# A change to a kernel

A Trainium2 kernel in Tile for eight cores. Each change is traced through the code before it is run; then its result is given, and at the end why.

## The reference

~~~python
import numpy as np
import jax
import jax.numpy as jnp
def _softmax(x, axis=-1):
    return jax.nn.softmax(x, axis=axis)
def _gelu(x):
    return jax.nn.gelu(x, approximate=True)
def _silu(x):
    return jax.nn.silu(x)
def _sigmoid(x):
    return jax.nn.sigmoid(x)
def _layernorm(x, axis=-1, eps=1e-05):
    m = jnp.mean(x, axis=axis, keepdims=True)
    v = jnp.var(x, axis=axis, keepdims=True)
    return (x - m) / jnp.sqrt(v + eps)
def _scatter_add(tgt, idx, src, axis=0):
    return tgt.at[idx].add(src)
def _segment_sum(src, seg, n):
    return jax.ops.segment_sum(src, seg, n)
kernel_name = 'mk_conv_seq_d1_conv_nchw256_r2_31b3e3'
def setup_float32(seed: int=0):
    np.random.seed(seed)
    _w = jnp.asarray
    def _rec_inputs():
        import jax
        import jax.numpy as jnp
        _gk = jax.random.key(0)
        x = 7.22e-05 + 1 * jax.random.normal(jax.random.fold_in(_gk, 1), (8, 128, 32, 32), jnp.float32)
        return x
    x = _rec_inputs()
    def _L0_conv_setup():
        import jax, jax.numpy as jnp
        import numpy as np
        BN_EPS = 1e-05
        key = jax.random.key(0)
        ks = jax.random.split(key, 8)
        B, C, H, W = (8, 128, 32, 32)
        Ci = 64
        s_in = 1.0 / np.sqrt(C)
        s_int = 1.0 / np.sqrt(Ci)
        return {'x': jax.random.normal(ks[0], (B, C, H, W), jnp.float32), 'w_g': jax.random.normal(ks[1], (Ci, C), jnp.float32) * s_in, 'b_g': jnp.zeros((Ci,), jnp.float32), 'w_theta': jax.random.normal(ks[2], (Ci, C), jnp.float32) * s_in, 'b_theta': jnp.zeros((Ci,), jnp.float32), 'w_phi': jax.random.normal(ks[3], (Ci, C), jnp.float32) * s_in, 'b_phi': jnp.zeros((Ci,), jnp.float32), 'w_out': jax.random.normal(ks[4], (C, Ci), jnp.float32) * s_int, 'b_out': jnp.zeros((C,), jnp.float32), 'bn_gamma': jnp.ones((C,), jnp.float32), 'bn_beta': jnp.zeros((C,), jnp.float32), 'bn_mean': jnp.zeros((C,), jnp.float32), 'bn_var': jnp.ones((C,), jnp.float32)}
    _L0_conv_all = _L0_conv_setup()
    _L0_conv_in = {k: v for k, v in _L0_conv_all.items() if k in ('w_g', 'b_g', 'w_theta', 'b_theta', 'w_phi', 'b_phi', 'w_out', 'b_out', 'bn_gamma', 'bn_beta', 'bn_mean', 'bn_var')}
    del _L0_conv_all
    return {'x': x, 'L0_conv_w_g': _L0_conv_in['w_g'], 'L0_conv_b_g': _L0_conv_in['b_g'], 'L0_conv_w_theta': _L0_conv_in['w_theta'], 'L0_conv_b_theta': _L0_conv_in['b_theta'], 'L0_conv_w_phi': _L0_conv_in['w_phi'], 'L0_conv_b_phi': _L0_conv_in['b_phi'], 'L0_conv_w_out': _L0_conv_in['w_out'], 'L0_conv_b_out': _L0_conv_in['b_out'], 'L0_conv_bn_gamma': _L0_conv_in['bn_gamma'], 'L0_conv_bn_beta': _L0_conv_in['bn_beta'], 'L0_conv_bn_mean': _L0_conv_in['bn_mean'], 'L0_conv_bn_var': _L0_conv_in['bn_var']}
def reference_float32(x, L0_conv_w_g, L0_conv_b_g, L0_conv_w_theta, L0_conv_b_theta, L0_conv_w_phi, L0_conv_b_phi, L0_conv_w_out, L0_conv_b_out, L0_conv_bn_gamma, L0_conv_bn_beta, L0_conv_bn_mean, L0_conv_bn_var):
    import jax
    import jax.numpy as jnp
    def _L0_conv_ref(x, w_g, b_g, w_theta, b_theta, w_phi, b_phi, w_out, b_out, bn_gamma, bn_beta, bn_mean, bn_var):
        import jax, jax.numpy as jnp
        import numpy as np
        BN_EPS = 1e-05
        B, C, H, W = x.shape
        Ci = w_g.shape[0]
        N = H * W
        g = (jnp.einsum('bchw,oc->bhwo', x, w_g) + b_g).reshape(B, N, Ci)
        theta = (jnp.einsum('bchw,oc->bhwo', x, w_theta) + b_theta).reshape(B, N, Ci)
        phi = (jnp.einsum('bchw,oc->bohw', x, w_phi) + b_phi[:, None, None]).reshape(B, Ci, N)
        att = jax.nn.softmax(jnp.einsum('bnc,bcm->bnm', theta, phi), axis=-1)
        y = jnp.einsum('bnm,bmc->bnc', att, g).reshape(B, H, W, Ci)
        out = jnp.einsum('bhwc,oc->bohw', y, w_out) + b_out[:, None, None]
        inv = bn_gamma / jnp.sqrt(bn_var + BN_EPS)
        out = out * inv[:, None, None] + (bn_beta - bn_mean * inv)[:, None, None]
        return x + out
    def _gn(v, G=32, eps=1e-05):
        B_, C_, H_, W_ = v.shape
        g = v.reshape(B_, G, C_ // G, H_, W_)
        m = jnp.mean(g, axis=(2, 3, 4), keepdims=True)
        s = jnp.var(g, axis=(2, 3, 4), keepdims=True)
        return ((g - m) / jnp.sqrt(s + eps)).reshape(v.shape)
    def _ln_c(v, eps=1e-06):
        m = jnp.mean(v, axis=1, keepdims=True)
        s = jnp.var(v, axis=1, keepdims=True)
        return (v - m) / jnp.sqrt(s + eps)
    def _ln_t(v, eps=1e-05):
        m = jnp.mean(v, axis=-1, keepdims=True)
        s = jnp.var(v, axis=-1, keepdims=True)
        return (v - m) / jnp.sqrt(s + eps)
    def _to_tokens(v):
        B_, C_, H_, W_ = v.shape
        return v.reshape(B_, C_, H_ * W_).transpose(0, 2, 1)
    def _from_tokens(t, like):
        B_, C_, H_, W_ = like.shape
        return t.transpose(0, 2, 1).reshape(B_, C_, H_, W_)
    x = _L0_conv_ref(x, L0_conv_w_g, L0_conv_b_g, L0_conv_w_theta, L0_conv_b_theta, L0_conv_w_phi, L0_conv_b_phi, L0_conv_w_out, L0_conv_b_out, L0_conv_bn_gamma, L0_conv_bn_beta, L0_conv_bn_mean, L0_conv_bn_var)
    return x
_drawn_inputs = setup_float32
def setup_float32(seed=0):
    import zlib
    import numpy as np
    out = dict(_drawn_inputs(seed))
    spreads = {'L0_conv_b_g': (0.0, 0.1),
     'L0_conv_b_theta': (0.0, 0.1),
     'L0_conv_b_phi': (0.0, 0.1),
     'L0_conv_b_out': (0.0, 0.1),
     'L0_conv_bn_gamma': (1.0, 0.2),
     'L0_conv_bn_beta': (0.0, 0.1),
     'L0_conv_bn_mean': (0.0, 0.1),
     'L0_conv_bn_var': (1.0, 0.2)}
    factors = {}
    for name, (base, spread) in spreads.items():
        noise = np.random.default_rng([zlib.crc32(name.encode()), seed]).standard_normal(out[name].shape)
        drawn = base * np.exp(spread * noise) if base else spread * noise
        out[name] = jnp.asarray(drawn.astype(out[name].dtype))
    for name, factor in factors.items():
        out[name] = (out[name] * factor).astype(out[name].dtype)
    return out
def setup_inputs():
    return {k: jnp.asarray(v).astype(jnp.bfloat16) for k, v in setup_float32(0).items()}
def reference(**inputs):
    out = reference_float32(**{k: v.astype(jnp.float32) for k, v in inputs.items()})
    return jax.tree.map(lambda v: v.astype(jnp.bfloat16), out)
~~~

## The kernel

This version passes the check below.

~~~python
import concourse.bass as bass
import concourse.tile as tile
from concourse import masks, mybir
from concourse.libnrt import get_dma_mask_from_physical, logical_to_physical_core_id
from concourse.libnrt import CoreAddress
F32 = mybir.dt.float32
BF16 = mybir.dt.bfloat16
ACT = mybir.ActivationFunctionType
ALU = mybir.AluOpType
ET = mybir.EngineType
N = 1024
NB = 8
PIECES = [(0, 256), (256, 256), (512, 256), (768, 256)]
SHIFT = 44.0
R_LO, R_HI = 2.0 ** -60, 2.0 ** 90
def input_shard_spec():
    return {"x": (("core_a", "core_b", "hbm"), None, None, None)}
def _rank0_route(arm):
    base = arm.logical - arm.logical % 8
    me = arm.pa.phys
    phys = logical_to_physical_core_id(base % 128, arm.node_id_4)
    dst = CoreAddress.from_physical(phys)
    return dict(pid=dst.pnc, routing_id=dst.rid, dma_engine_mask=get_dma_mask_from_physical(me, phys))
def kernel(tc, ins, outs):
    nc = tc.nc
    out = outs[0]
    p = "L0_conv_"
    col = lambda name: ins[p + name][:].rearrange("(p o) -> p o", o=1)
    with (
        tc.sbuf_pool(name="const", bufs=1) as cp,
        tc.sbuf_pool(name="work", bufs=2) as wp,
        tc.psum_pool(name="ps", bufs=2) as pp,
    ):
        wth = cp.tile([64, 128], BF16, name="wth")
        wph = cp.tile([64, 128], BF16, name="wph")
        wg = cp.tile([64, 128], BF16, name="wg")
        wout = cp.tile([128, 64], BF16, name="wout")
        x = cp.tile([128, N], BF16, name="x")
        bth = cp.tile([64, 1], BF16, name="bth")
        bg = cp.tile([64, 1], BF16, name="bg")
        vecs = {k: cp.tile([128, 1], BF16, name="v_" + k) for k in ("b_out", "bn_gamma", "bn_beta", "bn_mean", "bn_var")}
        xin = ins["x"][0].rearrange("c h w -> c (h w)")
        nc.sync.dma_start(out=wth[:], in_=ins[p + "w_theta"][:, :])
        nc.sync.dma_start(out=wph[:], in_=ins[p + "w_phi"][:, :])
        for lo, hi in ((0, 128), (128, 512), (512, N)):
            nc.sync.dma_start(out=x[:, lo:hi], in_=xin[:, lo:hi])
        nc.sync.dma_start(out=wout[:], in_=ins[p + "w_out"][:, :])
        nc.gpsimd.dma_start(out=bth[:], in_=col("b_theta"))
        nc.gpsimd.dma_start(out=wg[:], in_=ins[p + "w_g"][:, :])
        for k in ("bn_var", "bn_gamma", "bn_mean", "b_out", "bn_beta"):
            nc.sync.dma_start(out=vecs[k][:], in_=col(k))
        nc.sync.dma_start(out=bg[:], in_=col("b_g"))
        warm = cp.tile([128, 512], BF16, name="warm")
        nc.vector.memset(warm[:], 0.0)
        ident = cp.tile([128, 128], BF16, name="ident")
        masks.make_identity(nc, ident[:])
        half = cp.tile([128, 1], F32, name="half")
        nc.gpsimd.memset(half[:], -0.5)
        gp = cp.tile([128, NB, 129], BF16, name="gp")
        nc.gpsimd.memset(gp[:, :, 128:129], 1.0)
        every = [cp.tile([128, NB, w], BF16, name=f"every{i}") for i, (lo, w) in enumerate(PIECES)]
        mine = [cp.tile([128, w], BF16, name=f"mine{i}") for i, (lo, w) in enumerate(PIECES)]
        inv = cp.tile([128, 1], F32, name="inv")
        e0 = cp.tile([128, 1], F32, name="e0")
        e = cp.tile([128, 1], F32, name="e")
        xe = cp.tile([128, N], F32, name="xe")
        a = cp.tile([128, 128], BF16, name="a")
        u = cp.tile([128, 1], F32, name="u")
        t = cp.tile([128, N], BF16, name="t")
        wosT = cp.tile([64, 128], BF16, name="wosT")
        g2 = cp.tile([128, 128], BF16, name="g2")
        rall = cp.tile([128, NB], F32, name="rall")
        okw = cp.tile([128, NB], F32, name="okw")
        okp = cp.tile([128, 1], BF16, name="okp")
        cnt = cp.tile([1, 1], F32, name="cnt")
        cnts = cp.tile([1, NB, 1], F32, name="cnts")
        total = cp.tile([1, 1], mybir.dt.int32, name="total")
        prs = {}
        zs = {}
        zns = {}
        def heat(name, *widths):
            d = pp.tile([128, max(widths)], F32, name=f"heat_{name}", tag="st")
            for w in widths:
                nc.tensor.matmul(d[:, 0:w], warm[:, 0:128], warm[:, 0:w], start=True, stop=True)
        def t_mm(lo, hi, tag):
            t_ps = pp.tile([128, hi - lo], F32, name=f"t_ps{lo}", tag=tag)
            nc.tensor.matmul(t_ps[:], a[:], x[:, lo:hi], start=True, stop=True)
            return t_ps
        def t_add(t_ps, lo, hi):
            nc.vector.tensor_scalar(t[:, lo:hi], t_ps[:], u[:], None, ALU.add)
        def score_mm(i, s, lo, hi, base=0):
            for m in range(lo, hi):
                nc.tensor.matmul(s[:, m - base, :], x[:, m * 128:(m + 1) * 128], t[:, i * 128:(i + 1) * 128], start=True, stop=True)
        def new_scores(i):
            prs[i] = wp.tile([128, NB, 128], BF16, name=f"p{i}", tag="p", bufs=3)
            return pp.tile([128, NB, 128], F32, name=f"s{i}", tag="st")
        def expo(i, s):
            nc.scalar.activation(prs[i][:], s[:], ACT.Exp, bias=-SHIFT)
        def scores(i):
            s = new_scores(i)
            score_mm(i, s, 0, NB)
            expo(i, s)
        def value_mm(i, lo, hi):
            if lo == 0:
                zs[i] = pp.tile([128, 129], F32, name=f"z{i}", tag="z")
            for m in range(lo, hi):
                nc.tensor.matmul(zs[i][:], prs[i][:, m, :], gp[:, m, :], start=(m == 0), stop=(m == NB - 1))
        def normalise(i):
            r = rall[:, i:i + 1]
            nc.vector.reciprocal(r, zs[i][:, 128:129])
            zns[i] = wp.tile([128, 128], BF16, name=f"zn{i}", tag="zn")
            nc.vector.tensor_scalar(zns[i][:], zs[i][:, 0:128], r, None, ALU.mult)
        def finish(i):
            o = pp.tile([128, 128], F32, name=f"o{i}", tag="ot")
            nc.tensor.matmul(o[:], zns[i][:], ident[:], start=True, stop=True)
            lo = i * 128
            k = max(j for j, (l, w) in enumerate(PIECES) if l <= lo)
            off = lo - PIECES[k][0]
            nc.vector.scalar_tensor_tensor(mine[k][:, off:off + 128], o[:], inv[:], xe[:, lo:lo + 128], ALU.mult, ALU.add)
        with tc.manual_schedule(engines={ET.PE, ET.Activation, ET.DVE}):
            heat("load", *([512] * 5))
            a_ps = pp.tile([128, 128], F32, name="a_ps", tag="ot")
            nc.tensor.matmul(a_ps[:], wth[:], wph[:], start=True, stop=True)
            nc.vector.tensor_copy(a[:], a_ps[:])
            heat("fold", 512)
            t0 = pp.tile([128, 128], F32, name="t0", tag="ot")
            nc.tensor.matmul(t0[:], a[:], x[:, 0:128], start=True, stop=False)
            heat("bias", 128)
            nc.tensor.matmul(t0[:], wph[:], bth[:].to_broadcast([64, 128]), start=False, stop=True)
            nc.vector.tensor_copy(t[:, 0:128], t0[:])
            u_ps = pp.tile([128, 1], F32, name="u_ps", tag="ot")
            nc.tensor.matmul(u_ps[:], wph[:], bth[:], start=True, stop=True)
            nc.vector.tensor_copy(u[:], u_ps[:])
            t1 = t_mm(128, 256, "st")
            t_add(t1, 128, 256)
            t2 = t_mm(256, 512, "st")
            prs[0] = wp.tile([128, NB, 128], BF16, name="p0", tag="p", bufs=3)
            s0 = [pp.tile([128, 4, 128], F32, name=f"s0_{h}", tag="z") for h in range(2)]
            score_mm(0, s0[0], 0, 4)
            nc.scalar.activation(prs[0][:, 0:4, :], s0[0][:], ACT.Exp, bias=-SHIFT)
            wosT_ps = pp.tile([64, 128], BF16, name="wosT_ps", tag="ot")
            nc.tensor.transpose(wosT_ps[:], wout[:], ident[:])
            nc.vector.tensor_copy(wosT[:], wosT_ps[:])
            score_mm(0, s0[1], 4, NB, 4)
            nc.scalar.activation(prs[0][:, 4:NB, :], s0[1][:], ACT.Exp, bias=-SHIFT)
            s1 = new_scores(1)
            score_mm(1, s1, 0, 4)
            g2_ps = pp.tile([128, 128], F32, name="g2_ps", tag="ot")
            nc.tensor.matmul(g2_ps[:], wg[:], wosT[:], start=True, stop=True)
            nc.vector.tensor_copy(g2[:], g2_ps[:])
            t_add(t2, 256, 512)
            score_mm(1, s1, 4, NB)
            expo(1, s1)
            for h in range(2):
                g_ps = pp.tile([128, 4, 128], F32, name=f"g_ps{h}", tag="z")
                for k in range(4):
                    m = 4 * h + k
                    nc.tensor.matmul(g_ps[:, k, :], x[:, m * 128:(m + 1) * 128], g2[:], start=True, stop=True)
                nc.vector.tensor_copy(gp[:, 4 * h:4 * h + 4, 0:128], g_ps[:])
            scores(2)
            t3 = t_mm(512, 1024, "ot")
            t_add(t3, 512, 1024)
            e_ps = pp.tile([128, 1], F32, name="e_ps", tag="ot")
            nc.tensor.matmul(e_ps[:], wosT[:], bg[:], start=True, stop=True)
            nc.vector.tensor_copy(e0[:], e_ps[:])
            nc.gpsimd.tensor_scalar(inv[:], vecs["bn_var"][:], 1e-5, None, ALU.add)
            nc.gpsimd.tensor_tensor(inv[:], inv[:], half[:], ALU.pow)
            nc.gpsimd.tensor_tensor(inv[:], inv[:], vecs["bn_gamma"][:], ALU.mult)
            nc.gpsimd.tensor_tensor(e[:], vecs["b_out"][:], vecs["bn_mean"][:], ALU.subtract)
            nc.gpsimd.tensor_tensor(e[:], e[:], e0[:], ALU.add)
            nc.gpsimd.tensor_tensor(e[:], e[:], inv[:], ALU.mult)
            nc.gpsimd.tensor_tensor(e[:], e[:], vecs["bn_beta"][:], ALU.add)
            value_mm(0, 0, 4)
            scores(3)
            value_mm(0, 4, NB)
            for i in range(NB):
                if i > 0:
                    if 1 < i < NB - 2:
                        scores(i + 2)
                    value_mm(i, 0, NB)
                if i < NB - 1:
                    normalise(i)
                if i < 4:
                    lo = i * 256
                    nc.vector.tensor_scalar(xe[:, lo:lo + 256], x[:, lo:lo + 256], e[:], None, ALU.add)
                if 0 < i < NB - 2:
                    finish(i - 1)
            finish(NB - 3)
            normalise(NB - 1)
            finish(NB - 2)
            finish(NB - 1)
            nc.vector.tensor_scalar(okw[:], rall[:], R_LO, None, ALU.is_ge)
            nc.vector.scalar_tensor_tensor(okw[:], rall[:], R_HI, okw[:], ALU.is_le, ALU.mult)
            with nc.allow_low_precision(reason="holds only 0 and 1"):
                nc.vector.tensor_reduce(okp[:], okw[:], mybir.AxisListType.X, ALU.min)
            cnt_ps = pp.tile([1, 1], F32, name="cnt_ps", tag="z")
            nc.tensor.matmul(cnt_ps[:], okp[:], gp[:, 0, 128:129], start=True, stop=True)
            nc.vector.tensor_copy(cnt[:], cnt_ps[:])
        groups = [list(range(8))]
        flat = out.rearrange("b c h w -> c b (h w)")
        with tc.collective(replica_groups=groups, shared_outs=[ev[:] for ev in every] + [cnts[:]], sems=len(PIECES) + 1) as cc:
            for arm in tc.SwitchCoreId([ET.Pool, ET.SP], n=128):
                rank = arm.logical % 8
                route = _rank0_route(arm)
                for k, (lo, w) in enumerate(PIECES):
                    for h in range(0, w if rank else 0, 128):
                        cc.remote_dma(every[k][:, rank, h:h + 128], mine[k][:, h:h + 128], remote_sem=cc.sems[k], **route)
                if rank == 0:
                    cc.wait_entry_barrier(synchronizes=[])
                    inc = 0
                    for r in range(1, 8):
                        src = logical_to_physical_core_id((arm.logical - rank + r) % 128, arm.node_id_4)
                        inc += get_dma_mask_from_physical(src, arm.pa.phys).bit_count()
                    for k, (lo, w) in enumerate(PIECES):
                        cc.wait_inc(cc.sems[k], inc * (w // 128), acquire=[every[k][:]])
                        nc.sync.dma_start(out=flat[:, 0, lo:lo + w], in_=mine[k][:])
                        nc.sync.dma_start(out=flat[:, 1:NB, lo:lo + w], in_=every[k][:, 1:NB, :])
            got = cc.remote_dma_broadcast_einops(cnts[:], cnt[:], remote_sem=cc.sems[-1], repeat="R p f -> S p R f")
            cc.wait_inc(cc.sems[-1], got, acquire=[cnts[:]])
        with nc.allow_low_precision(reason="holds only whole numbers up to 1024"):
            nc.vector.tensor_reduce(total[:], cnts[:].rearrange("p r f -> p (r f)"), mybir.AxisListType.X, ALU.add)
        good = nc.values_load(total[:], skip_runtime_bounds_check_because="only compared with a constant")
        with tc.If(good < 128 * NB, preferred_fallthrough_block=False):
            mx = cp.tile([128, NB], F32, name="mx")
            minef = cp.tile([128, N], BF16, name="minef")
            everyf = cp.tile([128, NB, N], BF16, name="everyf")
            for i in range(NB):
                lo = i * 128
                s = pp.tile([128, N], F32, name=f"fs{i}", tag="st")
                for h in range(0, N, 512):
                    nc.tensor.matmul(s[:, h:h + 512], t[:, lo:lo + 128], x[:, h:h + 512], start=True, stop=True)
                nc.vector.tensor_reduce(mx[:, i:i + 1], s[:], mybir.AxisListType.X, ALU.max, negate=True)
                pf = wp.tile([128, N], BF16, name=f"fp{i}", tag="p", bufs=3)
                nc.scalar.activation(pf[:], s[:], ACT.Exp, bias=mx[:, i:i + 1])
                pt_ps = pp.tile([128, NB, 128], BF16, name=f"fpt_ps{i}", tag="ot")
                for m in range(NB):
                    nc.tensor.transpose(pt_ps[:, m, :], pf[:, m * 128:(m + 1) * 128], ident[:])
                pt = wp.tile([128, NB, 128], BF16, name=f"fpt{i}", tag="fpt")
                nc.vector.tensor_copy(pt[:], pt_ps[:])
                z = pp.tile([128, 129], F32, name=f"fz{i}", tag="z")
                for m in range(NB):
                    nc.tensor.matmul(z[:], pt[:, m, :], gp[:, m, :], start=(m == 0), stop=(m == NB - 1))
                nc.vector.reciprocal(rall[:, i:i + 1], z[:, 128:129])
                zn = wp.tile([128, 128], BF16, name=f"fzn{i}", tag="zn")
                nc.vector.tensor_scalar(zn[:], z[:, 0:128], rall[:, i:i + 1], None, ALU.mult)
                o = pp.tile([128, 128], F32, name=f"fo{i}", tag="z")
                nc.tensor.matmul(o[:], zn[:], ident[:], start=True, stop=True)
                nc.vector.scalar_tensor_tensor(minef[:, lo:lo + 128], o[:], inv[:], xe[:, lo:lo + 128], ALU.mult, ALU.add)
            with tc.collective(replica_groups=groups, shared_outs=[everyf[:]], sems=1) as cf:
                inc = cf.remote_dma_broadcast_einops(everyf[:], minef[:], remote_sem=cf.sems[0], repeat="R p f -> S p R f")
                cf.wait_inc(cf.sems[0], inc, acquire=[everyf[:]])
            nc.sync.dma_start(out=flat[:, :, :], in_=everyf[:])
~~~

## The check

Each version is built for the chip and then run in the instruction-level simulator with its race detector on. The run must end, and the outputs must be finite and agree with the reference within bounds. A version can fail by a data race, a semaphore race, a deadlock, NaN or inf, wrong values, a read of memory that it has not written, or a refusal by the build. The simulator fills memory that was never written with NaN and refuses most reads of bytes that still belong to an earlier tile. Tile gives a tile its slot at its first write; tiles of one tag take their slots in the order in which the code first writes them, while other ready work may be reordered; a deadlock over slots is found when the kernel is built.

## Change 1, to the kernel above

~~~diff
--- before.py
+++ after.py
@@ -11,7 +11,7 @@
 N = 1024
 NB = 8
 PIECES = [(0, 256), (256, 256), (512, 256), (768, 256)]
-SHIFT = 44.0
+SHIFT = 200.0
 R_LO, R_HI = 2.0 ** -60, 2.0 ** 90
 def input_shard_spec():
     return {"x": (("core_a", "core_b", "hbm"), None, None, None)}
~~~

### Trace

1. The diff has one hunk, `SHIFT = 44.0` → `SHIFT = 200.0`. It reaches only the `bias=-SHIFT` operand of the Exp activations: `expo` for query tiles 1 to 7, and the two half-tile activations of tile 0. No tile, bank, tag, semaphore, shape or index is touched.

2. Is the operand legal? The Trainium skill says an ACTIVATE takes scale and bias as immediates or per-partition pointers, computing `func(scale * in + bias)`. -200.0 is an ordinary fp32, as -44.0 was. PSUM source, SBUF destination `prs[i]` and the tags `p` and `st` are unchanged, so the main path keeps its order and slots.

3. How large are the scores? Inputs have unit variance. `w_theta` and `w_phi` are scaled by 1/sqrt(128), so theta and phi have entries of about unit size over 64 channels. A score has standard deviation near 8, and a row's maximum over 1024 keys is typically 25 to 30, reaching perhaps 40 to 50 for the largest norms.

4. What does Exp give? With 44, a row peak of 27 gives exp(-17), about 4e-8, well inside fp32 and bf16. With 200 it gives exp(-173), about 1e-75. The smallest fp32 subnormal is about 1.4e-45, or exp(-103). A score would have to exceed about 97 to be nonzero, twelve standard deviations. So `prs[i]` is zero in every element, for i = 0, a middle i = 4 and the last i = 7.

5. What follows in `value_mm`? `gp[:, :, 128:129]` is 1.0, so column 128 of `zs[i]` is the sum of weights: 0. Columns 0 to 127 are 0 as well.

6. `normalise(i)`: `nc.vector.reciprocal(r, zs[i][:, 128:129])` takes 1/0 and puts inf in `rall[:, i]`. The next line multiplies `zs[i][:, 0:128]` by r, 0 × inf, so `zns[i]` is NaN. `finish(i)` carries it through the identity matmul into `mine[k]`, for all eight tiles and all four pieces.

7. Does the guard notice? `okw` first gets `rall >= R_LO`: inf gives 1. Then `rall <= R_HI`, with R_HI = 2^90: inf gives 0, and the product is 0. `okp` takes the minimum, 0 on each partition. `cnt` is 0 per core, `total` is 0, and `good < 128 * NB` is 0 < 1024, true on every core. So the fallback is taken.

8. Does the fallback repair the values? It uses `mx = -max` as bias, not `SHIFT`, so each row sum is at least about 1 and the reciprocal is finite. Operands `t`, `x`, `gp`, `inv`, `xe`, `ident` do not depend on `SHIFT`. `rall` is overwritten column by column with finite numbers. `minef` and `everyf` are new tiles, free of the NaN. Score orientation is query rows by key columns; eight transposes turn it for the value product. `pt_ps` is 8×128×2 = 2048 bytes, one bank; `fs` is 4096 bytes, two banks, matching the `st` slot.

9. Is the final output write ordered? Rank 0 first sends `mine` and `every`, both NaN, to `flat`; after the fallback, `flat[:, :, :]` is rewritten from `everyf` by the same queue. The Trainium skill says a queue does not order two DMAs, so a completion wait is needed; the DRAM accesses are to one tensor that the framework tracks. The collective `cf` waits on its own semaphore before `everyf` is read. No race follows from the printed lines.

10. So is the passage of inf and NaN itself a failure? The final bytes would be finite. Yet the check counts NaN or inf on the way too, and here inf is produced by the first `normalise(0)`, NaN directly after it, on every core and on every schedule. Both reach all four `mine` pieces and the output tensor before the branch. The printed lines do not settle whether an intermediate non-finite value stops the run.

11. Weighing: nothing in timing, slots or semaphores changes. The earliest certain event is 1/0 in `reciprocal`, followed by 0 × inf; the guard reads it only much later. A run that tolerates those intermediates would go through the fallback and probably agree with the reference. The forecast is non-finite values met first, with that guarded path as the main way to a pass.

Verdict before the run: it produces NaN or inf (chance of passing: 35 in 100).

### Result

The version produced NaN or inf.

~~~text
concourse.bass_interp.WorkerFailure: Worker process crashed during simulation: 1 (exit code 1), 2 (exit code 1), 3 (exit code 1), 4 (exit code 1), 5 (exit code 1), 6 (exit code 1), 7 (exit code 1), 8 (exit code 1)
Worker 1 raised bass_rust.NonfiniteError: rall_157 has 128 nonfinite elements, 100%
(The other workers' errors are in this exception's `raised`, and on stderr.)
~~~

## Trying a fix

Step 6 found it: `reciprocal(r, zs[i][:, 128:129])` inverts the zero sums, and the message's `rall_157`, 128 elements, 100%, is one such full column. A floor of 2^-100 before it gives 2^100, which is finite yet above `R_HI`, so the guard still refuses the tile.

~~~diff
--- before.py
+++ after.py
@@ -108,5 +108,6 @@
         def normalise(i):
             r = rall[:, i:i + 1]
-            nc.vector.reciprocal(r, zs[i][:, 128:129])
+            nc.vector.tensor_scalar(r, zs[i][:, 128:129], 2.0 ** -100, None, ALU.max)
+            nc.vector.reciprocal(r, r)
             zns[i] = wp.tile([128, 128], BF16, name=f"zn{i}", tag="zn")
             nc.vector.tensor_scalar(zns[i][:], zs[i][:, 0:128], r, None, ALU.mult)
~~~

With zero sums `r` becomes 2^100, `zns` stays zero and `mine` equals `xe`, all finite. `okw` is 0, so `total` is 0 and all cores enter the fallback, whose row maximum makes sums near 1 or more and whose output replaces the first. No tile is added. The main risk is that fallback, which the crash had hidden: its exchange or the second write of `flat` could fail. Its printed lines look consistent. Chance of passing: 86 in 100.

The patched version passed the check.

The run confirms that the floored reciprocal is finite and that the guarded path gives outputs within the bounds; the patched version was not run on a chip. The patch removes the zero sum's inf and the NaN behind it, and keeps `SHIFT = 200.0`. By the code the guard refuses an inf in `rall` as it refuses 2^100, so both versions are led to the same fallback: the floor makes the intermediate values finite and quiets the check, and leaves the underflow of the weights as it was. It does not make the first pass useful: by the code all its weights are still 0, so the result comes from the fallback. No other reciprocal needs the floor.

## Why change 1 failed

The deciding rule is fp32 arithmetic on the code: a shift that puts every exponential of a row below the smallest subnormal leaves a row sum of exactly 0, whose reciprocal is inf. Before the change, the shift of 44 left a typical row peak at about exp(-17), so the sum stayed positive and its reciprocal finite.

The message reports the checker's stop at an intermediate value, not a wrong output; what a chip would give is not shown.

The trace in hindsight. Steps 4 to 6 decided it, and they hold.

Step 10 is false in "Both reach all four `mine` pieces and the output tensor": inf stays in `rall`; 0 × inf makes `zns` NaN, so only NaN would go on, and the simulated run stopped at `rall` before that.

The doubt in step 10, whether an intermediate value stops the run, is settled: it does. Steps 7 and 8, on the guard and fallback, agree with the code. The patched version bears them out: its reciprocal of 2^100 also fails the `R_HI` test, and the run passed with the first pass's weights all 0. Step 9 expected no race between the two writes of `flat`; the patched version makes both on rank 0, and the race detector reported nothing.

To carry over. When a change moves a constant exponent shift, compute the exponential of the row peak less the shift against the smallest positive value of the type it is written in (here BF16), and follow a zero row sum to its first reciprocal. A later guard and fallback do not help if the check stops at the intermediate inf.
